# A change to a kernel

A Trainium2 kernel in raw Bass. Each change is traced through the code before it is run; then its result is given, and at the end why.

## The inputs

From the reference program:

~~~python
kernel_name = 'mk_flamingo_gated_d2_seqx_r8_5703f4'
~~~

The reference program's inputs, by name, type and shape:

~~~text
x: float32 [2, 512, 128]
ctx_768: float32 [2, 154, 96]
mask_BxS2_bk0: bool [2, 154]
g_xattn: float32 [2]
g_ffn: float32 [2]
L0_xattn_ln_x_g: float32 [96]
L0_xattn_ln_x_b: float32 [96]
L0_xattn_ln_l_g: float32 [128]
L0_xattn_ln_l_b: float32 [128]
L0_xattn_qn_g: float32 [64]
L0_xattn_kn_g: float32 [64]
L0_xattn_Wq: float32 [128, 128]
L0_xattn_Wkv: float32 [256, 96]
L0_xattn_Wlkv: float32 [256, 128]
L0_xattn_Wo: float32 [128, 128]
L0_xattn_bo: float32 [128]
L0_ffn_Wr: float32 [128, 8]
L0_ffn_Wg: float32 [8, 128, 512]
L0_ffn_Wu: float32 [8, 128, 512]
L0_ffn_Wd: float32 [8, 512, 128]
L1_xattn_wq: float32 [128, 128]
L1_xattn_bq: float32 [128]
L1_xattn_wk: float32 [96, 128]
L1_xattn_bk: float32 [128]
L1_xattn_wv: float32 [96, 128]
L1_xattn_bv: float32 [128]
L1_xattn_wo: float32 [128, 128]
L1_xattn_bo: float32 [128]
L1_ffn_Ws1: float32 [128, 512]
L1_ffn_bs1: float32 [512]
L1_ffn_Ws2: float32 [256, 128]
L1_ffn_bs2: float32 [128]
L1_ffn_We1: float32 [12, 128, 768]
L1_ffn_be1: float32 [12, 768]
L1_ffn_We2: float32 [12, 384, 128]
L1_ffn_be2: float32 [12, 128]
L1_ffn_Wr: float32 [128, 12]
L1_ffn_br: float32 [12]
~~~

## The kernel

This version passes the check below. Parts that the changes do not touch are left out, as marked.

~~~python
from contextlib import ExitStack
import concourse.bass as bass
from concourse import mybir
from concourse.alu_op_type import AluOpType as ALU
ACT = mybir.ActivationFunctionType
AX = mybir.AxisListType
F32 = mybir.dt.float32
F32R = mybir.dt.float32r
U8 = mybir.dt.uint8
I32 = mybir.dt.int32
P = 128
B, S, D = 2, 512, 128
T = B * S // P
TB = S // P
N = B * S
CK, DC = 154, 96
KR = CK - P
H0, HD0 = 2, 64
H1, HD1 = 16, 8
G1 = 4
E0, E1 = 8, 12
LN_EPS = 1e-5
RMS_EPS2 = 1e-16
TAU = 1.5
DEPTH_SCALE = 1.0 / 12 ** 0.5
BIG = 1e30
LO = 16
BANKS = 8
COLS = 512
class Layer:
    def __init__(self, experts, blocks, function, shared_blocks):
        self.experts, self.blocks, self.function = experts, blocks, function
        self.shared_blocks = shared_blocks
        self.pairs = experts // 2
        self.steps = 4 * blocks
        self.all_experts = experts + (1 if shared_blocks else 0)
    def place(self, s, last):
        if last and s >= self.steps and self.shared_blocks:
            r = s - self.steps
            return 4 + r // self.shared_blocks, r % self.shared_blocks, self.shared_blocks
        return s // self.blocks, s % self.blocks, self.blocks
    def last_steps(self):
        return self.steps + 2 * self.shared_blocks
def flamingo(nc, A, out):
    with ExitStack() as ctx:
        def sb(name, shape, dt=F32):
            return ctx.enter_context(nc.sbuf_tensor(name, shape, dt))
        def sem(name):
            return ctx.enter_context(nc.semaphore(name))
# ... lines 50 to 52 left out
        ident = sb("ident", [P, P])
        sel = sb("sel", [P, 13, P], F32R)
        rev = sb("rev", [P, 16])
        revi = sb("revi", [P, 16], I32)
        zero = sb("zero", [P, 1])
        half = sb("half", [P, 32])
        stats = sb("stats", [P, T, 6])
        mv = sb("mv", [P, T, 2])
        rstd = sb("rstd", [P, T])
        cstats = sb("cstats", [P, 4, 6])
        cmv = sb("cmv", [P, 4, 2])
        crstd = sb("crstd", [P, 4])
        ctx_rows = sb("ctx_rows", [P, 4, DC])
# ... lines 66 to 89 left out
        beT = sb("beT", [P, 76])
# ... lines 91 to 95 left out
        pad1 = sb("pad1", [P, 1])
# ... lines 97 to 115 left out
        biases = sb("biases", [P, 2, 6])
        selp = sb("selp", [P, 2, P], F32R)
        selpk = sb("selpk", [P, P], F32R)
        raw = sb("raw", [P, 2, 1536])
        wh = sb("wh", [P, 2, 1536], F32R)
        wl = sb("wl", [P, 2, 1536], F32R)
# ... lines 122 to 129 left out
        rcp = act_out
        ps = ctx.enter_context(nc.psum_tensor("ps", [P, BANKS, COLS], F32))
# ... lines 132 to 142 left out
        staged, turn_psum, turned_a, turned_v = (sem(n) for n in ("staged", "turn_psum", "turned_a", "turned_v"))
        kv_ready = sem("kv_ready")
        mx_psum, mx_used, zh_ready, zl_ready = (sem(n) for n in ("mx_psum", "mx_used", "zh_ready", "zl_ready"))
        q1_psum, kv1_psum, k1_staged, k1_psum, k1_ready, q1_staged, q1_turned = (
            sem(n) for n in ("q1_psum", "kv1_psum", "k1_staged", "k1_psum", "k1_ready", "q1_staged", "q1_turned"))
        q1_turn_psum, q1_full_psum, q1_full, mx1_psum, mx1_used, shift1_staged = (
            sem(n) for n in ("q1_turn_psum", "q1_full_psum", "q1_full", "mx1_psum", "mx1_used", "shift1_staged"))
        beT_psum, beT_ready, yinit_psum, y_init = (sem(n) for n in ("beT_psum", "beT_ready", "yinit_psum", "y_init"))
        shift_staged, shift_psum, shift_ready = sem("shift_staged"), sem("shift_psum"), sem("shift_ready")
        scores_ready, probs_ready, pv_done = sem("scores_ready"), sem("probs_ready"), sem("pv_done")
        oT_ready, o_psum, res_ready = sem("oT_ready"), sem("o_psum"), sem("res_ready")
        route_psum, gap_ready, e_ready, comb_staged, comb_psum, comb_ready = (
            sem(n) for n in ("route_psum", "gap_ready", "e_ready", "comb_staged", "comb_psum", "comb_ready"))
        y_turned, y_added, out_done = sem("y_turned"), sem("y_added"), sem("out_done")
        ffn_sem = [{n: sem(f"{n}_{i}") for n in (
            "w_in_a", "w_in_b", "w_high", "w_split", "g_ready", "u_ready", "act_ready", "hid_ready", "hh_ready",
            "hl_ready", "down_done", "y_used", "y_summed", "c_ready", "c_copied")} for i in range(2)]
        HEAD_START = {"hid_ready": 1, "hl_ready": 2, "down_done": 2, "y_used": 2, "c_copied": 2}
        LAYERS = [Layer(E0, 4, ACT.Silu, 0), Layer(E1, 3, ACT.Gelu, 2)]
        def bcast(ap, *shape):
            return ap.broadcast_to(list(shape))
        def linked(eng, link):
            count = [0]
            def do(ins, wait=True):
                count[0] += 1
                ins.then_inc(link, 1)
                if wait:
                    eng.wait_ge(link, count[0])
            return do
# ... lines 172 to 188 left out
        def _(sp):
# ... lines 190 to 218 left out
            def expert_loads(layer, e, b):
                into = ffn_sem[layer][("w_in_a", "w_in_b")[b]]
                w = LAYERS[layer].blocks * P
                if layer == 0:
                    srcs = [A["L0_ffn_Wg"][e, :, :].rearrange("a p n -> p (a n)"),
                            A["L0_ffn_Wu"][e, :, :].rearrange("a p n -> p (a n)")]
                    sp.dma_start(raw[:, b, 0:w], srcs[0]).then_inc(into, 16)
                    sp.dma_start(raw[:, b, w:2 * w], srcs[1]).then_inc(into, 16)
                    down = A["L0_ffn_Wd"][e, :, :]
                else:
                    sp.dma_start(raw[:, b, 0:2 * w], A["L1_ffn_We1"][e, :, :].rearrange("a p n -> p (a n)")).then_inc(into, 32)
                    down = A["L1_ffn_We2"][e, :, :]
                sp.dma_start(raw[:, b, 2 * w:3 * w].rearrange("p (c n) -> p c n", n=P),
                             down.rearrange("a (c p) n -> p (a c) n", p=P)).then_inc(into, 16)
            def layer_loads(layer):
                L, q = LAYERS[layer], ffn_sem[layer]
                if layer == 1:
                    sp.wait_ge(ffn_sem[0]["w_split"], E0)
                for b in range(2):
                    expert_loads(layer, slice(b, b + 1), b)
                with sp.Fori(1, L.pairs) as k:
                    for b in range(2):
                        sp.wait_ge(q["w_split"], 2 * k + b - 1)
                        expert_loads(layer, bass.ds(2 * k + b, 1), b)
            layer_loads(0)
# ... lines 244 to 259 left out
            layer_loads(1)
            sp.wait_ge(ffn_sem[1]["w_split"], E1 - 1)
            sp.dma_start(raw[:, 0, 0:4 * P], A["L1_ffn_Ws1"]).then_inc(ffn_sem[1]["w_in_a"], 32)
            sp.dma_start(raw[:, 0, 4 * P:6 * P].rearrange("p (c n) -> p c n", n=P),
                         A["L1_ffn_Ws2"].rearrange("(c p) n -> p c n", p=P)).then_inc(ffn_sem[1]["w_in_a"], 16)
            for m in range(2):
                sp.wait_ge(y_added, 2 + m + 1)
# ... lines 267 to 270 left out
        def turned_to0(i):
            if i < 4:
                h, c = divmod(i, 2)
                return q_s0[:, h, c * COLS:(c + 1) * COLS].rearrange("p (a k) -> p a k", a=4)
            if i < 12:
                part, b, h = (i - 4) // 4, (i - 4) // 2 % 2, (i - 4) % 2
                return k_a0[:, part, b, h, P:5 * P].rearrange("p (a k) -> p a k", a=4)
            part, packed = divmod(i - 12, 2)
            dst = k_b0[:, part, :, :, :] if packed else k_a0[:, part, :, :, 0:P]
            return dst
        def turned_from0(i, a):
            if i < 4:
                h, c = divmod(i, 2)
                return st_q0[:, 4 * c + a, h, :]
            if i < 12:
                part, b, h = (i - 4) // 4, (i - 4) // 2 % 2, (i - 4) % 2
                return st_k0[:, part, 4 * b + a, h, :]
            part, packed = divmod(i - 12, 2)
            b, h = divmod(a, 2)
            return st_c0[part][:, 2 * packed + b, h, :].bitcast(F32)
        def turned_bank0(i):
            shape = "p (a k) -> p a k" if i < 12 else "p (b h k) -> p b h k"
            return ps[:, i % 8, :].rearrange(shape, k=P, **({} if i < 12 else {"b": B}))
# ... lines 294 to 309 left out
                last.then_inc(mx1_psum, 1)
        @block.gpsimd
        def _(pool):
            do = linked(pool, pool_link)
            pool.memset(mcol8[:, :], 0).then_inc(const_ready, 1)
            pool.memset(zero[:, :], 0.0)
            pool.memset(half[:, :], -0.5).then_inc(const_ready, 1)
            do(pool.memset(ident[:, :], 0.0))
            pool.affine_select(out=ident[:, :], in_=ident[:, :], compare_op=ALU.not_equal, fill=1.0, base=0,
                               pattern=[[-1, P]], channel_multiplier=1).then_inc(const_ready, 1)
            pool.memset(comb_st[:, :, :], 0.0).then_inc(zeroed, 1)
            pool.memset(cT[:, 2:4, :], 0.0).then_inc(zeroed, 1)
            pool.memset(rT[:, 2:4, :], 0.0).then_inc(zeroed, 1)
# ... lines 323 to 325 left out
            def power(count, dst, exponents, x=None):
                pool.wait_ge(var_ready, count)
                pool.tensor_tensor(dst, dst if x is None else x, exponents, ALU.pow).then_inc(rstd_ready, 1)
            pool.wait_ge(const_ready, 3)
            power(1, crstd[:, :], half[:, 0:4])
# ... lines 331 to 345 left out
            last.then_inc(const_ready, 1)
            do(pool.iota(revi[:, :], pattern=[[-1, 16]], base=12, channel_multiplier=0))
            pool.tensor_copy(rev[:, :], revi[:, :]).then_inc(const_ready, 1)
            do(pool.memset(pad1[:, :], 0.0))
            for j in range(4):
                rows = pad1[32 * j:32 * j + 32, :]
                do(pool.affine_select(out=rows, in_=rows, compare_op=ALU.is_ge, fill=-BIG, base=KR - 1,
                                      pattern=[[0, 1]], channel_multiplier=-1))
            pool.memset(beR[:, :], 0.0).then_inc(const_ready, 1)
            pool.memset(be2[:, :], 0.0).then_inc(const_ready, 1)
            def ffn(layer, between):
                L, q = LAYERS[layer], ffn_sem[layer]
                width = 3 * L.blocks * P
                def split(e, k, b, w):
                    pool.wait_ge(q[("w_in_a", "w_in_b")[b]], 48 * (k + 1))
                    pool.tensor_tensor(wh[:, b, 0:w], raw[:, b, 0:w], zero[:, 0:1].broadcast_to([P, w]), ALU.add)\
                        .then_inc(q["w_high"], 1)
                    expert = slice(e, e + 1) if isinstance(e, int) else bass.ds(e, 1)
                    pool.tensor_copy(selp[:, b:b + 1, :], sel[:, expert, :])
                    if layer == 1:
                        cols = slice(6 * e, min(6 * e + 6, 76)) if isinstance(e, int) else bass.ds(6 * e, 6)
                        pool.tensor_copy(biases[:, b, 0:4 if isinstance(e, int) and e == E1 else 6], beT[:, cols])
                    pool.wait_ge(q["w_high"], e + 1)
                    pool.tensor_tensor(wl[:, b, 0:w], raw[:, b, 0:w], wh[:, b, 0:w].bitcast(F32),
                                       ALU.subtract).then_inc(q["w_split"], 1)
                def add_y(m, n):
                    pool.wait_ge(q["y_used"], m + 3)
                    pool.wait_ge(q["y_summed"], m + 1)
                    part = yT[:, n * COLS:(n + 1) * COLS]
                    pool.tensor_tensor(part, part, ytmp[:, n, :], ALU.add).then_inc(q["y_summed"], 1)
                if layer == 1:
                    pool.wait_ge(beT_ready, 1)
                    pool.wait_ge(ffn_sem[0]["down_done"], LAYERS[0].pairs * LAYERS[0].steps + 2)
                for e in range(2):
                    split(e, 0, e, width)
                between()
                with pool.Fori(0, L.pairs - 1) as k:
                    for b in range(2):
                        for n in range(2):
                            add_y(4 * k + 2 * b + n, n)
                        pool.wait_ge(q["down_done"], L.steps * k + (b + 1) * 2 * L.blocks + 2)
                        split(2 * k + 2 + b, k + 1, b, width)
                k = L.pairs - 1
                for b in range(2):
                    for n in range(2):
                        add_y(4 * k + 2 * b + n, n)
                    if b == 0 and L.shared_blocks:
                        pool.wait_ge(q["down_done"], L.steps * k + 2 * L.blocks + 2)
                        split(2 * k + 2, k + 1, 0, 3 * L.shared_blocks * P)
                if L.shared_blocks:
                    for n in range(2):
                        add_y(4 * k + 4 + n, n)
            def before_layer0():
                power(5, rstd[:, :], half[:, 0:T])
                do(pool.memset(yT[:, :], 0.0))
                pool.sem_inc(ffn_sem[0]["y_summed"], 2)
                pool.memset(stage[:, :], 0.0).then_inc(zeroed, 1)
                pool.memset(v_a[:, :], 0.0).then_inc(zeroed, 1)
                pool.memset(v_b[:, :], 0.0).then_inc(zeroed, 1)
                pool.memset(k_a[:, :].bitcast(F32), 0.0).then_inc(zeroed, 1)
            def before_layer1():
                power(7, rstd[:, :], half[:, 0:T])
                pool.wait_ge(y_init, 2)
                pool.sem_inc(ffn_sem[1]["y_summed"], 2)
            ffn(0, before_layer0)
            power(6, rstd[:, :], half[:, 0:T])
            ffn(1, before_layer1)
        @block.scalar
        def _(act):
            def copy(dst, src):
                return act.activation(dst, src, ACT.Copy)
            def ffn(layer):
                L, q = LAYERS[layer], ffn_sem[layer]
                def gate(k, s, last):
                    u, j, blocks = L.place(s, last)
                    g = L.steps * k + s
                    act.wait_ge(q["g_ready"], g + 1)
                    act.wait_ge(q["hid_ready"], max(g, 1) if isinstance(g, int) else g)
                    bias = 0.0
                    if layer == 1:
                        act.wait_ge(q["w_split"], 2 * k + u // 2 + 1)
                        bias = biases[:, (u // 2) % 2, blocks + j:blocks + j + 1]
                    act.activation(act_out[:, s % 2, :], ps[:, s % 2, :], L.function, bias=bias)\
                        .then_inc(q["act_ready"], 1)
                def high(k, s, last):
                    u, j, blocks = L.place(s, last)
                    g = L.steps * k + s
                    act.wait_ge(q["hid_ready"], g + 2)
                    act.wait_ge(q["down_done"], g + 1)
                    copy(hh[:, s % 2, :], ps[:, 2 + s % 4, :]).then_inc(q["hh_ready"], 1)
                    if j == 0:
                        m, n = 4 * k + u, u % 2
                        act.wait_ge(q["c_ready"], m + 1)
                        act.wait_ge(q["y_used"], m + 1)
                        copy(cbs[:, n, :], ps[:, 6 + n, :]).then_inc(q["c_copied"], 1)
                gate(0, 0, False)
                with act.Fori(0, L.pairs - 1) as k:
                    for s in range(L.steps):
                        gate(k, s + 1, False)
                        high(k, s, False)
                k = L.pairs - 1
                for s in range(L.last_steps()):
                    if s + 1 < L.last_steps():
                        gate(k, s + 1, True)
                    high(k, s, True)
            def exponentials(units, base, bias_of):
                for u in range(units):
                    act.wait_ge(scores_ready, base + u + 1)
                    if u >= 4:
                        act.wait_ge(pv_done, base + u - 3)
                    act.activation(probs[:, u % 4, :], ps[:, u % 4, :], ACT.Exp, bias=bias_of(u))\
                        .then_inc(probs_ready, 1)
            def turned_tokens(count, first_bank, parts):
                for m in range(2):
                    act.wait_ge(zT_psum, count + m + 1)
                    cols = slice(m * COLS, (m + 1) * COLS)
                    copy(zT[:, cols], ps[:, first_bank + m, :]).then_inc(zT_ready, 1)
                    if parts:
                        copy(zh[:, cols], ps[:, first_bank + m, :]).then_inc(zh_ready, 1)
            def gap_exponential(count):
                act.wait_ge(gap_ready, count)
                act.activation(small[:, 15, 0:T], small[:, 15, 0:T], ACT.Exp).then_inc(e_ready, 1)
            def combine_columns(count):
                for m in range(2):
                    act.wait_ge(comb_psum, count + m + 1)
                    copy(combT[:, m * COLS:(m + 1) * COLS], ps[:, 5 + m, :]).then_inc(comb_ready, 1)
            act.wait_ge(vec_in, N_VEC)
            act.activation(tg[:, :], gates[:, :], ACT.Tanh).then_inc(gate_ready, 1)
            act.wait_ge(wT_psum, 1)
            copy(wcat[:, :], ps[:, 2, 0:3 * P])
            copy(wkvT[:, :], ps[0:DC, 3, 0:2 * P])
            copy(woT[:, :], ps[:, 3, 2 * P:3 * P]).then_inc(wT_ready, 1)
            act.wait_ge(cT_psum, 1)
            act.wait_ge(zeroed, 3)
# ... lines 480 to 499 left out
            for t in range(T):
                act.wait_ge(proj_psum, t + 1)
                copy(qkv[:, t, :], ps[:, t % 4, 0:3 * P]).then_inc(proj_used, 1)
            act.wait_ge(zeroed, 7)
            act.wait_ge(proj_used, T)
# ... lines 505 to 515 left out
            for i in range(0, 16, 2):
                act.wait_ge(turn_psum, i + 1)
                copy(turned_to0(i), turned_bank0(i)).then_inc(turned_a, 1)
            for m in range(2):
                act.wait_ge(shift_psum, m + 1)
                copy(combT[:, m * COLS:(m + 1) * COLS], ps[:, m, :]).then_inc(shift_ready, 1)
            def bias0(u):
                b, r = divmod(u, 11)
                if r == 10:
                    return mcol[:, 2 + b:3 + b]
                return mcol[:, b:b + 1] if r % 5 == 0 else 0.0
            exponentials(22, 0, bias0)
            turned_tokens(2, 2, True)
            gap_exponential(1)
            combine_columns(0)
            ffn(0)
            act.wait_ge(beT_psum, 1)
            copy(beT[:, :], ps[:, 7, 0:76]).then_inc(beT_ready, 1)
            turned_tokens(4, 0, False)
            def queries(done, t):
                copy(q_s1[:, :, t * P:(t + 1) * P], ps[:, 6 if done is q1_turned else 7, :]
                     .rearrange("p (g k) -> p g k", g=G1)).then_inc(done, 1)
            for t in range(T + 1):
                if t < T:
                    act.wait_ge(q1_turn_psum, t + 1)
                    queries(q1_turned, t)
                if t >= 2:
                    act.wait_ge(q1_full_psum, t - 1)
                    queries(q1_full, t - 2)
            act.wait_ge(q1_full_psum, T)
            queries(q1_full, T - 1)
            exponentials(40, 22, lambda u: pad1[:, :] if u % 5 == 4 else 0.0)
            turned_tokens(6, 2, True)
            gap_exponential(2)
            combine_columns(2)
            for m in range(2):
                act.wait_ge(yinit_psum, m + 1)
                copy(yT[:, m * COLS:(m + 1) * COLS], ps[:, (4, 7)[m], :]).then_inc(y_init, 1)
            ffn(1)
        @block.tensor
        def _(pe):
            def turn(dst, src, rows=P):
                return pe.transpose(dst, src, ident[0:rows, 0:rows])
            def ffn(layer):
                L, q = LAYERS[layer], ffn_sem[layer]
                def up(k, s, last):
                    u, j, blocks = L.place(s, last)
                    g = L.steps * k + s
                    e, b, n = 2 * k + u // 2, (u // 2) % 2, u % 2
                    if j == 0 and n == 0:
                        pe.wait_ge(q["w_split"], e + 1)
                    if not isinstance(g, int) or g >= 2:
                        pe.wait_ge(q["act_ready"], g - 1)
                        pe.wait_ge(q["hl_ready"], g - 1)
                    cols = slice(n * COLS, (n + 1) * COLS)
                    for bank, at, done in ((s % 2, layer, "g_ready"), (2 + s % 4, 1 - layer, "u_ready")):
                        w = slice((at * blocks + j) * P, (at * blocks + j + 1) * P)
                        pe.matmul(ps[:, bank, :], wl[:, b, w], zh[:, cols], start=True, stop=False)
                        pe.matmul(ps[:, bank, :], wh[:, b, w], zl[:, cols], start=False, stop=False)
                        pe.matmul(ps[:, bank, :], wh[:, b, w], zh[:, cols], start=False, stop=True)\
                            .then_inc(q[done], 1)
                def spread(m, b, n):
                    pe.wait_ge(q["y_used"], m + 1)
                    pe.matmul(ps[:, 6 + n, :], selp[:, b, :], combT[:, n * COLS:(n + 1) * COLS],
                              start=True, stop=True).then_inc(q["c_ready"], 1)
                def down(k, s, last):
                    u, j, blocks = L.place(s, last)
                    g = L.steps * k + s
                    m, b, n = 4 * k + u, (u // 2) % 2, u % 2
                    if j == 0:
                        pe.wait_ge(q["c_copied"], m + 3)
                    pe.wait_ge(q["hh_ready"], g + 1)
                    pe.wait_ge(q["hl_ready"], g + 3)
                    w = slice((2 * blocks + j) * P, (2 * blocks + j + 1) * P)
                    bank = ps[:, 6 + n, :]
                    pe.matmul(bank, wl[:, b, w], hh[:, s % 2, :], start=(j == 0), stop=False)
                    pe.matmul(bank, wh[:, b, w], hl[:, s % 2, :], start=False, stop=False)
                    pe.matmul(bank, wh[:, b, w], hh[:, s % 2, :], start=False, stop=(j == blocks - 1))\
                        .then_inc(q["down_done"], 1)
                    if j == blocks - 1 and not (last and s + 1 == L.last_steps()):
                        spread(m + 1, ((u + 1) // 2) % 2, (u + 1) % 2)
                LEAD = 3
                for s in range(LEAD):
                    up(0, s, False)
                spread(0, 0, 0)
                with pe.Fori(0, L.pairs - 1) as k:
                    for s in range(L.steps):
                        up(k, s + LEAD, False)
                        down(k, s, False)
                k = L.pairs - 1
                for s in range(L.last_steps()):
                    if s + LEAD < L.last_steps():
                        up(k, s + LEAD, True)
                    down(k, s, True)
            def turn_tokens(index, first_bank):
                for t in range(T):
                    pe.wait_ge(z_ready, T * index + t + 1)
                    last = turn(ps[:, first_bank + t // 4, t % 4 * P:(t % 4 + 1) * P], z[:, t, :])
                    if t % 4 == 3:
                        last.then_inc(zT_psum, 1)
            def attend(units, base, scores, values):
                def score(u):
                    if u >= 4:
                        pe.wait_ge(probs_ready, base + u - 3)
                    scores(u, ps[:, u % 4, :]).then_inc(scores_ready, 1)
                score(0)
                score(1)
                for u in range(units):
                    if u + 2 < units:
                        score(u + 2)
                    pe.wait_ge(probs_ready, base + u + 1)
                    values(u, probs[:, u % 4, :]).then_inc(pv_done, 1)
            def project_out(layer, w):
                for t in range(T):
                    if t % 4 == 0:
                        pe.wait_ge(oT_ready, 4 * layer + 2 * (t // 4) + 2)
                    last = pe.matmul(ps[:, t // 4, t % 4 * P:(t % 4 + 1) * P], oT[:, t * P:(t + 1) * P], w,
                                     start=True, stop=True)
                    if t % 4 == 3:
                        last.then_inc(o_psum, 1)
            def route(layer, w, experts):
                pe.wait_ge(zT_ready, 4 + 4 * layer)
                for t in range(T):
                    last = pe.matmul(ps[:, 4, t * 16:t * 16 + experts], zT[:, t * P:(t + 1) * P], w,
                                     start=True, stop=True)
                last.then_inc(route_psum, 1)
            def turn_combine(layer):
                pe.wait_ge(comb_staged, layer + 1)
                for t in range(T):
                    last = turn(ps[:, 5 + t // 4, t % 4 * P:(t % 4 + 1) * P], comb_st[:, t, :])
                    if t % 4 == 3:
                        last.then_inc(comb_psum, 1)
            def before_experts(layer):
                pe.wait_ge(zh_ready, 2 * layer + 2)
                pe.wait_ge(zl_ready, 2 * layer + 2)
                pe.wait_ge(comb_ready, 2 * layer + 2)
            def turn_result(layer):
                q, units = ffn_sem[layer], 2 * LAYERS[layer].all_experts
                pe.wait_ge(q["y_summed"], units + 2)
                for t in range(T):
                    last = turn(ps[:, t // 4, t % 4 * P:(t % 4 + 1) * P], yT[:, t * P:(t + 1) * P])
                    if t % 4 == 3:
                        last.then_inc(y_turned, 1)
# ... lines 659 to 688 left out
            for i in range(16):
                pe.wait_ge(staged, 2 if i < 4 else 3)
                if i >= 8:
                    done = turned_v if i % 2 else turned_a
# ... lines 693 to 711 left out
            for t in range(T):
                last = turn(ps[:, t // 4, t % 4 * P:(t % 4 + 1) * P], comb_st[:, t, :])
                if t % 4 == 3:
                    last.then_inc(shift_psum, 1)
            def scores0(u, bank):
                b, r = divmod(u, 11)
                heads = (0, 1) if r == 10 else (r // 5,)
# ... lines 719 to 728 left out
            def values0(u, p):
                b, r = divmod(u, 11)
                if r < 10:
                    return pe.matmul(ps[:, 4 + 2 * b + r // 5, :], v_a0[:, 5 * b + r % 5, r // 5, :], p,
                                     start=(r % 5 == 0), stop=False, skip_group_check=True)
                for h in range(H0):
                    last = pe.matmul(ps[:, 4 + 2 * b + h, :], v_b0[:, b, h, :], p, start=False, stop=True,
                                     skip_group_check=True)
                return last
# ... lines 738 to 769 left out
            pe.wait_ge(k1_ready, 4)
            def turn_queries(t, bank, done):
                for g in range(G1):
                    last = turn(ps[:, bank, g * P:(g + 1) * P],
                                st_q1[:, t, 4 * g:4 * g + 4, :].rearrange("p h c -> p (h c)"))
                last.then_inc(done, 1)
            def full_queries(t):
                pe.wait_ge(shift1_staged, t + 1)
                if t >= 1:
                    pe.wait_ge(q1_full, t)
                turn_queries(t, 7, q1_full_psum)
# ... lines 781 to 791 left out
            full_queries(T - 1)
            def scores1(u, bank):
                b, r = divmod(u, 20)
                g, j = divmod(r, 5)
                k = k_b1[:, b, g, :] if j == 4 else k_a1[:, b, g, j, :]
                return pe.matmul(bank, k, q_s1[:, g, b * COLS:(b + 1) * COLS], start=True, stop=True)
            def values1(u, p):
                b, r = divmod(u, 20)
                g, j = divmod(r, 5)
                a, c = divmod(g, 2)
                if j == 4:
                    v = v_b1[:, b, a, c * P:(c + 1) * P]
                else:
                    v = v_a1[:, b, a, (4 * c + j) * P:(4 * c + j + 1) * P]
                return pe.matmul(ps[:, 4 + 2 * b + a, :], v, p, start=(c == 0 and j == 0), stop=(c == 1 and j == 4))
# ... lines 807 to 821 left out
        def _(dve):
            do = linked(dve, dve_link)
            def statistics(x, st, out_mv, parts):
                for i, (rows, m) in enumerate(parts):
                    do(dve.bn_stats(st[0:rows, m, :], x[0:rows, m, :]), i == len(parts) - 1)
                for i, (rows, m) in enumerate(parts):
                    do(dve.bn_aggr(out_mv[0:rows, m, :], st[0:rows, m, :]), i == len(parts) - 1)
            def normalize(index, twice=False):
                statistics(xres, stats, mv, [(P, t) for t in range(T)])
                var = mv[:, :, 1:2].rearrange("p t o -> p (t o)")
                a, c = (1 + LN_EPS, LN_EPS * LN_EPS) if twice else (1.0, LN_EPS)
                dve.tensor_scalar(rstd[:, :], var, a, c, ALU.mult, ALU.add).then_inc(var_ready, 1)
                dve.wait_ge(rstd_ready, (2, 5, 6, 7)[index])
                for t in range(T):
                    dve.tensor_scalar(z[:, t, :], xres[:, t, :], mv[:, t, 0:1], rstd[:, t:t + 1],
                                      ALU.subtract, ALU.mult).then_inc(z_ready, 1)
            def add_bias(index, bias):
                dve.wait_ge(gate_ready, 1)
                dve.wait_ge(z_ready, T * (index + 1))
                do(dve.scalar_tensor_tensor(out=xres[:, :, :], in0=bias.unsqueeze(1).broadcast_to([P, T, D]),
                                            scalar=tg[:, index // 2:index // 2 + 1], in1=xres[:, :, :],
                                            op0=ALU.mult, op1=ALU.add))
            def divide_by_sums(layer, units):
                for b in range(B):
                    dve.wait_ge(pv_done, 22 * layer + units * (b + 1))
                    for i in range(2):
                        bank = ps[:, 4 + 2 * b + i, :]
                        do(dve.reciprocal(rcp[0:64, i, :], bank[64:P, :]))
                        dve.tensor_tensor(oT[64 * i:64 * i + 64, b * COLS:(b + 1) * COLS], bank[0:64, :],
                                          rcp[0:64, i, :], ALU.mult).then_inc(oT_ready, 1)
            def add_attention(layer):
                for m in range(2):
                    dve.wait_ge(o_psum, 2 * layer + m + 1)
                    part = xres[:, 4 * m:4 * m + 4, :].rearrange("p t d -> p (t d)")
                    do(dve.scalar_tensor_tensor(out=part, in0=ps[:, m, :], scalar=tg[:, layer:layer + 1],
                                                in1=part, op0=ALU.mult, op1=ALU.add))
            def low_tokens(layer):
                for m in range(2):
                    dve.wait_ge(zh_ready, 2 * layer + m + 1)
                    cols = slice(m * COLS, (m + 1) * COLS)
                    dve.tensor_tensor(zl[:, cols], ps[:, 2 + m, :], zh[:, cols].bitcast(F32), ALU.subtract)\
                        .then_inc(zl_ready, 1)
            def choose(layer, experts):
                def v(i, n=experts):
                    return small[:, i, 0:T * n].rearrange("p (t e) -> p t e", t=T)
                def row(i):
                    return small[:, i, 0:T]
                def over(i, n=experts):
                    return small[:, i, 0:T].unsqueeze(2).broadcast_to([P, T, n])
# ... lines 871 to 879 left out
                for i, source in ((0, 0), (1, 5)):
# ... lines 881 to 885 left out
                    if i == 0:
                        do(dve.scalar_tensor_tensor(out=v(5), in0=v(1), scalar=-BIG, in1=v(0), op0=ALU.mult, op1=ALU.add))
                dve.tensor_tensor(row(15), row(14), row(13), ALU.subtract).then_inc(gap_ready, 1)
                dve.wait_ge(e_ready, layer + 1)
                do(dve.tensor_scalar(row(6), row(15), 1.0, None, ALU.add))
# ... lines 891 to 904 left out
            def ffn(layer):
                L, q = LAYERS[layer], ffn_sem[layer]
                def multiply(k, s, last):
                    bank = ps[:, 2 + s % 4, :]
                    u, j, blocks = L.place(s, last)
                    g = L.steps * k + s
                    dve.wait_ge(q["act_ready"], g + 1)
                    dve.wait_ge(q["u_ready"], g + 1)
                    if layer == 0:
                        ins = dve.tensor_tensor(bank, bank, act_out[:, s % 2, :], ALU.mult)
                    else:
                        ins = dve.scalar_tensor_tensor(
                            out=bank, in0=bank, scalar=biases[:, (u // 2) % 2, j:j + 1],
                            in1=act_out[:, s % 2, :], op0=ALU.add, op1=ALU.mult)
                    ins.then_inc(q["hid_ready"], 1)
                def low(k, s):
                    g = L.steps * k + s
                    dve.wait_ge(q["hid_ready"], g + 2)
                    dve.wait_ge(q["hh_ready"], g + 1)
                    dve.wait_ge(q["down_done"], g + 1)
                    dve.tensor_tensor(hl[:, s % 2, :], ps[:, 2 + s % 4, :], hh[:, s % 2, :].bitcast(F32),
                                      ALU.subtract).then_inc(q["hl_ready"], 1)
                def weigh(k, u, end):
                    m, n = 4 * k + u, u % 2
                    dve.wait_ge(q["down_done"], L.steps * k + end + 2)
                    dve.wait_ge(q["c_copied"], m + 3)
                    dve.wait_ge(q["y_summed"], m + 1)
                    dve.tensor_tensor(ytmp[:, n, :], ps[:, 6 + n, :], cbs[:, n, :], ALU.mult).then_inc(q["y_used"], 1)
                multiply(0, 0, False)
                multiply(0, 1, False)
                low(0, 0)
                with dve.Fori(0, L.pairs - 1) as k:
                    for s in range(1, L.steps + 1):
                        multiply(k, s + 1, False)
                        low(k, s)
                        if s % L.blocks == 0:
                            weigh(k, s // L.blocks - 1, s)
                k, total = L.pairs - 1, L.last_steps()
                for s in range(1, total + 1):
                    if s + 1 < total:
                        multiply(k, s + 1, True)
                    if s < total:
                        low(k, s)
                    u, j, blocks = L.place(s - 1, True)
                    if j == blocks - 1:
                        weigh(k, u, s)
            def add_result(layer):
                for m in range(2):
                    dve.wait_ge(y_turned, 2 * layer + m + 1)
                    part = xres[:, 4 * m:4 * m + 4, :].rearrange("p t d -> p (t d)")
                    dve.tensor_tensor(part, part, ps[:, m, :], ALU.add).then_inc(y_added, 1)
                dve.wait_ge(y_added, 2 * layer + 2)
            do(dve.memset(crstd[:, :], 1.0))
# ... lines 958 to 960 left out
            dve.tensor_scalar(crstd[0:KR, 2:4], cmv[0:KR, 2:4, 1:2].rearrange("p a o -> p (a o)"), LN_EPS, None,
                              ALU.add).then_inc(var_ready, 1)
            dve.wait_ge(rstd_ready, 1)
            for m in range(4):
                rows = slice(0, P if m < 2 else KR)
                dve.tensor_scalar(ctx_z[rows, m, :], ctx_rows[rows, m, :], cmv[rows, m, 0:1], crstd[rows, m:m + 1],
                                  ALU.subtract, ALU.mult).then_inc(cz_ready, 1)
            dve.wait_ge(x_in, 16)
            normalize(0, twice=True)
# ... lines 970 to 1021 left out
            for u in range(2 * T):
                t, h = divmod(u, 2)
                dve.wait_ge(mx_psum, u + 1)
                lat, con = ps[:, 2 * (u % 4), :], ps[:, 2 * (u % 4) + 1, 0:CK]
                do(dve.tensor_tensor(mtmp[:, u % 2, 0:CK], con, maskB[:, t // TB, :], ALU.add))
                do(dve.tensor_reduce(mx[:, t, 2 * h + 1:2 * h + 2], mtmp[:, u % 2, 0:CK], AX.X, ALU.max), False)
                dve.tensor_reduce(mx[:, t, 2 * h:2 * h + 1], lat, AX.X, ALU.max).then_inc(mx_used, 1)
            dve.wait_ge(mx_used, 2 * T)
            pair = mx[:, :, 0:4].rearrange("p t (h i) -> p t h i", h=H0)
            do(dve.tensor_reduce(small[:, 0, 0:2 * T].rearrange("p (t h) -> p t h", t=T), pair, AX.X, ALU.max))
            dve.wait_ge(zeroed, 1)
            dve.tensor_scalar(comb_st[:, :, 0:2].bitcast(F32R), small[:, 0, 0:2 * T].rearrange("p (t h) -> p t h", t=T),
                              -1.0, None, ALU.mult).then_inc(shift_staged, 1)
            divide_by_sums(0, 11)
            add_attention(0)
            normalize(1)
            low_tokens(0)
            choose(0, E0)
            ffn(0)
            add_result(0)
# ... lines 1042 to 1083 left out
            for i in range(4):
                dve.wait_ge(k1_psum, i + 1)
                bank = ps[:, (6, 7, 4, 5)[i], :].rearrange("p (g k) -> p g k", g=G1)
                if i >= 2:
                    dve.tensor_copy(k_b1[:, i - 2, :, :], bank).then_inc(k1_ready, 1)
                    continue
                for j in range(4):
# ... lines 1091 to 1093 left out
            for t in range(T):
                for g in range(G1 + 1):
                    dve.wait_ge(mx1_psum, 5 * t + g + 1)
                    if g < G1:
                        dve.tensor_reduce(mx[:, t, 4 * g:4 * g + 4], ps[:, g, :].rearrange("p (j k) -> p j k", j=4),
                                          AX.X, ALU.max).then_inc(mx1_used, 1)
                    else:
                        dve.tensor_reduce(mx[:, t, H1:2 * H1], ps[:, 4 + t % 2, :].rearrange("p (h k) -> p h k", h=H1)
                                          [:, :, 0:KR], AX.X, ALU.max).then_inc(mx1_used, 1)
                dve.wait_ge(mx1_used, 5 * t + 5)
                do(dve.tensor_tensor(small[:, t % 2, 0:H1], mx[:, t, 0:H1], mx[:, t, H1:2 * H1], ALU.max))
                dve.tensor_scalar(st_q1[:, t, :, 24:25].rearrange("p h o -> p (h o)").bitcast(F32R),
                                  small[:, t % 2, 0:H1], -1.0, None, ALU.mult).then_inc(shift1_staged, 1)
            divide_by_sums(1, 20)
            add_attention(1)
            normalize(3)
            low_tokens(1)
            choose(1, E1)
            ffn(1)
            add_result(1)
_INS = ["x", "ctx_768", "mask_BxS2_bk0", "g_xattn", "g_ffn", "L0_xattn_ln_x_g", "L0_xattn_ln_x_b",
# ... lines 1115 to 1119 left out
def kernel(**inputs):
# ... lines 1121 to 1125 left out
    for name in _INS:
        a = np.ascontiguousarray(inputs[name])
        arrays[f"in_{name}"] = a
        aps[name] = nc.dram_tensor(f"in_{name}", a.shape, mybir.dt.from_np(a.dtype), kind="ExternalInput").ap()
    out = nc.dram_tensor("out_x", (B, S, D), F32, kind="ExternalOutput").ap()
# ... lines 1131 to 1134 left out
~~~

## The check

Each version is built for the chip and then run in the instruction-level simulator with its race detector on. The run must end, and the outputs must be finite and agree with the reference within bounds. A version can fail by a data race, a semaphore race, a deadlock, NaN or inf, wrong values, a read of memory that it has not written, or a refusal by the build. The simulator fills memory that was never written with NaN and refuses most reads of bytes that still belong to an earlier tile.

## Change 1, to the kernel above

~~~diff
--- before.py
+++ after.py
@@ -56,6 +56,7 @@
         revi = sb("revi", [P, 16], I32)
         zero = sb("zero", [P, 1])
         half = sb("half", [P, 32])
+        minus = sb("minus", [P, 1])
         stats = sb("stats", [P, T, 6])
         mv = sb("mv", [P, T, 2])
         rstd = sb("rstd", [P, T])
@@ -150,12 +151,13 @@
         beT_psum, beT_ready, yinit_psum, y_init = (sem(n) for n in ("beT_psum", "beT_ready", "yinit_psum", "y_init"))
         shift_staged, shift_psum, shift_ready = sem("shift_staged"), sem("shift_psum"), sem("shift_ready")
         scores_ready, probs_ready, pv_done = sem("scores_ready"), sem("probs_ready"), sem("pv_done")
+        sums_ready, rcp_ready = sem("sums_ready"), sem("rcp_ready")
         oT_ready, o_psum, res_ready = sem("oT_ready"), sem("o_psum"), sem("res_ready")
         route_psum, gap_ready, e_ready, comb_staged, comb_psum, comb_ready = (
             sem(n) for n in ("route_psum", "gap_ready", "e_ready", "comb_staged", "comb_psum", "comb_ready"))
         y_turned, y_added, out_done = sem("y_turned"), sem("y_added"), sem("out_done")
         ffn_sem = [{n: sem(f"{n}_{i}") for n in (
-            "w_in_a", "w_in_b", "w_high", "w_split", "g_ready", "u_ready", "act_ready", "hid_ready", "hh_ready",
+            "w_in_a", "w_in_b", "w_high", "up_split", "w_split", "g_ready", "u_ready", "act_ready", "hid_ready", "hh_ready",
             "hl_ready", "down_done", "y_used", "y_summed", "c_ready", "c_copied")} for i in range(2)]
         HEAD_START = {"hid_ready": 1, "hl_ready": 2, "down_done": 2, "y_used": 2, "c_copied": 2}
         LAYERS = [Layer(E0, 4, ACT.Silu, 0), Layer(E1, 3, ACT.Gelu, 2)]
@@ -313,6 +315,7 @@
             do = linked(pool, pool_link)
             pool.memset(mcol8[:, :], 0).then_inc(const_ready, 1)
             pool.memset(zero[:, :], 0.0)
+            pool.memset(minus[:, :], -1.0)
             pool.memset(half[:, :], -0.5).then_inc(const_ready, 1)
             do(pool.memset(ident[:, :], 0.0))
             pool.affine_select(out=ident[:, :], in_=ident[:, :], compare_op=ALU.not_equal, fill=1.0, base=0,
@@ -353,20 +356,33 @@
                                       pattern=[[0, 1]], channel_multiplier=-1))
             pool.memset(beR[:, :], 0.0).then_inc(const_ready, 1)
             pool.memset(be2[:, :], 0.0).then_inc(const_ready, 1)
+            def reciprocals(layer):
+                for b in range(B):
+                    for i in range(2):
+                        pool.wait_ge(sums_ready, 4 * layer + 2 * b + i + 1)
+                        pool.tensor_tensor(rcp[0:64, i, :], rcp[0:64, i, :],
+                                           minus[0:64, 0:1].broadcast_to([64, COLS]), ALU.pow).then_inc(rcp_ready, 1)
             def ffn(layer, between):
                 L, q = LAYERS[layer], ffn_sem[layer]
-                width = 3 * L.blocks * P
-                def split(e, k, b, w):
+                def split_up(e, k, b, blocks):
+                    w = 2 * blocks * P
                     pool.wait_ge(q[("w_in_a", "w_in_b")[b]], 48 * (k + 1))
                     pool.tensor_tensor(wh[:, b, 0:w], raw[:, b, 0:w], zero[:, 0:1].broadcast_to([P, w]), ALU.add)\
                         .then_inc(q["w_high"], 1)
+                    if layer == 1:
+                        cols = slice(6 * e, 6 * e + 2 * blocks) if isinstance(e, int) else bass.ds(6 * e, 6)
+                        pool.tensor_copy(biases[:, b, 0:2 * blocks], beT[:, cols])
+                    pool.wait_ge(q["w_high"], 2 * e + 1)
+                    pool.tensor_tensor(wl[:, b, 0:w], raw[:, b, 0:w], wh[:, b, 0:w].bitcast(F32),
+                                       ALU.subtract).then_inc(q["up_split"], 1)
+                def split_down(e, b, blocks):
+                    cols = slice(2 * blocks * P, 3 * blocks * P)
+                    pool.tensor_tensor(wh[:, b, cols], raw[:, b, cols], zero[:, 0:1].broadcast_to([P, blocks * P]),
+                                       ALU.add).then_inc(q["w_high"], 1)
                     expert = slice(e, e + 1) if isinstance(e, int) else bass.ds(e, 1)
                     pool.tensor_copy(selp[:, b:b + 1, :], sel[:, expert, :])
-                    if layer == 1:
-                        cols = slice(6 * e, min(6 * e + 6, 76)) if isinstance(e, int) else bass.ds(6 * e, 6)
-                        pool.tensor_copy(biases[:, b, 0:4 if isinstance(e, int) and e == E1 else 6], beT[:, cols])
-                    pool.wait_ge(q["w_high"], e + 1)
-                    pool.tensor_tensor(wl[:, b, 0:w], raw[:, b, 0:w], wh[:, b, 0:w].bitcast(F32),
+                    pool.wait_ge(q["w_high"], 2 * e + 2)
+                    pool.tensor_tensor(wl[:, b, cols], raw[:, b, cols], wh[:, b, cols].bitcast(F32),
                                        ALU.subtract).then_inc(q["w_split"], 1)
                 def add_y(m, n):
                     pool.wait_ge(q["y_used"], m + 3)
@@ -377,25 +393,34 @@
                     pool.wait_ge(beT_ready, 1)
                     pool.wait_ge(ffn_sem[0]["down_done"], LAYERS[0].pairs * LAYERS[0].steps + 2)
                 for e in range(2):
-                    split(e, 0, e, width)
+                    split_up(e, 0, e, L.blocks)
+                    split_down(e, e, L.blocks)
                 between()
                 with pool.Fori(0, L.pairs - 1) as k:
                     for b in range(2):
+                        used = L.steps * k + (b + 1) * 2 * L.blocks
+                        pool.wait_ge(q["hid_ready"], used + 1)
+                        split_up(2 * k + 2 + b, k + 1, b, L.blocks)
                         for n in range(2):
                             add_y(4 * k + 2 * b + n, n)
-                        pool.wait_ge(q["down_done"], L.steps * k + (b + 1) * 2 * L.blocks + 2)
-                        split(2 * k + 2 + b, k + 1, b, width)
+                        pool.wait_ge(q["down_done"], used + 2)
+                        split_down(2 * k + 2 + b, b, L.blocks)
                 k = L.pairs - 1
                 for b in range(2):
+                    used = L.steps * k + (b + 1) * 2 * L.blocks
+                    if b == 0 and L.shared_blocks:
+                        pool.wait_ge(q["hid_ready"], used + 1)
+                        split_up(2 * k + 2, k + 1, 0, L.shared_blocks)
                     for n in range(2):
                         add_y(4 * k + 2 * b + n, n)
                     if b == 0 and L.shared_blocks:
-                        pool.wait_ge(q["down_done"], L.steps * k + 2 * L.blocks + 2)
-                        split(2 * k + 2, k + 1, 0, 3 * L.shared_blocks * P)
+                        pool.wait_ge(q["down_done"], used + 2)
+                        split_down(2 * k + 2, 0, L.shared_blocks)
                 if L.shared_blocks:
                     for n in range(2):
                         add_y(4 * k + 4 + n, n)
             def before_layer0():
+                reciprocals(0)
                 power(5, rstd[:, :], half[:, 0:T])
                 do(pool.memset(yT[:, :], 0.0))
                 pool.sem_inc(ffn_sem[0]["y_summed"], 2)
@@ -404,6 +429,7 @@
                 pool.memset(v_b[:, :], 0.0).then_inc(zeroed, 1)
                 pool.memset(k_a[:, :].bitcast(F32), 0.0).then_inc(zeroed, 1)
             def before_layer1():
+                reciprocals(1)
                 power(7, rstd[:, :], half[:, 0:T])
                 pool.wait_ge(y_init, 2)
                 pool.sem_inc(ffn_sem[1]["y_summed"], 2)
@@ -423,7 +449,7 @@
                     act.wait_ge(q["hid_ready"], max(g, 1) if isinstance(g, int) else g)
                     bias = 0.0
                     if layer == 1:
-                        act.wait_ge(q["w_split"], 2 * k + u // 2 + 1)
+                        act.wait_ge(q["up_split"], 2 * k + u // 2 + 1)
                         bias = biases[:, (u // 2) % 2, blocks + j:blocks + j + 1]
                     act.activation(act_out[:, s % 2, :], ps[:, s % 2, :], L.function, bias=bias)\
                         .then_inc(q["act_ready"], 1)
@@ -448,13 +474,22 @@
                     if s + 1 < L.last_steps():
                         gate(k, s + 1, True)
                     high(k, s, True)
-            def exponentials(units, base, bias_of):
+            def copy_sums(layer, b, units):
+                act.wait_ge(pv_done, 22 * layer + units * (b + 1))
+                for i in range(2):
+                    if b == 1:
+                        act.wait_ge(oT_ready, 4 * layer + i + 1)
+                    copy(rcp[0:64, i, :], ps[64:P, 4 + 2 * b + i, :]).then_inc(sums_ready, 1)
+            def exponentials(layer, units, base, bias_of):
                 for u in range(units):
+                    if u == units // 2 + 2:
+                        copy_sums(layer, 0, units // 2)
                     act.wait_ge(scores_ready, base + u + 1)
                     if u >= 4:
                         act.wait_ge(pv_done, base + u - 3)
                     act.activation(probs[:, u % 4, :], ps[:, u % 4, :], ACT.Exp, bias=bias_of(u))\
                         .then_inc(probs_ready, 1)
+                copy_sums(layer, 1, units // 2)
             def turned_tokens(count, first_bank, parts):
                 for m in range(2):
                     act.wait_ge(zT_psum, count + m + 1)
@@ -524,7 +559,7 @@
                 if r == 10:
                     return mcol[:, 2 + b:3 + b]
                 return mcol[:, b:b + 1] if r % 5 == 0 else 0.0
-            exponentials(22, 0, bias0)
+            exponentials(0, 22, 0, bias0)
             turned_tokens(2, 2, True)
             gap_exponential(1)
             combine_columns(0)
@@ -544,7 +579,7 @@
                     queries(q1_full, t - 2)
             act.wait_ge(q1_full_psum, T)
             queries(q1_full, T - 1)
-            exponentials(40, 22, lambda u: pad1[:, :] if u % 5 == 4 else 0.0)
+            exponentials(1, 40, 22, lambda u: pad1[:, :] if u % 5 == 4 else 0.0)
             turned_tokens(6, 2, True)
             gap_exponential(2)
             combine_columns(2)
@@ -563,7 +598,7 @@
                     g = L.steps * k + s
                     e, b, n = 2 * k + u // 2, (u // 2) % 2, u % 2
                     if j == 0 and n == 0:
-                        pe.wait_ge(q["w_split"], e + 1)
+                        pe.wait_ge(q["up_split"], e + 1)
                     if not isinstance(g, int) or g >= 2:
                         pe.wait_ge(q["act_ready"], g - 1)
                         pe.wait_ge(q["hl_ready"], g - 1)
@@ -574,7 +609,9 @@
                         pe.matmul(ps[:, bank, :], wh[:, b, w], zl[:, cols], start=False, stop=False)
                         pe.matmul(ps[:, bank, :], wh[:, b, w], zh[:, cols], start=False, stop=True)\
                             .then_inc(q[done], 1)
-                def spread(m, b, n):
+                def spread(m, e, b, n):
+                    if n == 0:
+                        pe.wait_ge(q["w_split"], e + 1)
                     pe.wait_ge(q["y_used"], m + 1)
                     pe.matmul(ps[:, 6 + n, :], selp[:, b, :], combT[:, n * COLS:(n + 1) * COLS],
                               start=True, stop=True).then_inc(q["c_ready"], 1)
@@ -593,11 +630,11 @@
                     pe.matmul(bank, wh[:, b, w], hh[:, s % 2, :], start=False, stop=(j == blocks - 1))\
                         .then_inc(q["down_done"], 1)
                     if j == blocks - 1 and not (last and s + 1 == L.last_steps()):
-                        spread(m + 1, ((u + 1) // 2) % 2, (u + 1) % 2)
+                        spread(m + 1, 2 * k + (u + 1) // 2, ((u + 1) // 2) % 2, (u + 1) % 2)
                 LEAD = 3
                 for s in range(LEAD):
                     up(0, s, False)
-                spread(0, 0, 0)
+                spread(0, 0, 0, 0)
                 with pe.Fori(0, L.pairs - 1) as k:
                     for s in range(L.steps):
                         up(k, s + LEAD, False)
@@ -841,12 +878,11 @@
                 do(dve.scalar_tensor_tensor(out=xres[:, :, :], in0=bias.unsqueeze(1).broadcast_to([P, T, D]),
                                             scalar=tg[:, index // 2:index // 2 + 1], in1=xres[:, :, :],
                                             op0=ALU.mult, op1=ALU.add))
-            def divide_by_sums(layer, units):
+            def divide_by_sums(layer):
                 for b in range(B):
-                    dve.wait_ge(pv_done, 22 * layer + units * (b + 1))
                     for i in range(2):
                         bank = ps[:, 4 + 2 * b + i, :]
-                        do(dve.reciprocal(rcp[0:64, i, :], bank[64:P, :]))
+                        dve.wait_ge(rcp_ready, 4 * layer + 2 * b + i + 1)
                         dve.tensor_tensor(oT[64 * i:64 * i + 64, b * COLS:(b + 1) * COLS], bank[0:64, :],
                                           rcp[0:64, i, :], ALU.mult).then_inc(oT_ready, 1)
             def add_attention(layer):
@@ -1032,7 +1068,7 @@
             dve.wait_ge(zeroed, 1)
             dve.tensor_scalar(comb_st[:, :, 0:2].bitcast(F32R), small[:, 0, 0:2 * T].rearrange("p (t h) -> p t h", t=T),
                               -1.0, None, ALU.mult).then_inc(shift_staged, 1)
-            divide_by_sums(0, 11)
+            divide_by_sums(0)
             add_attention(0)
             normalize(1)
             low_tokens(0)
@@ -1104,7 +1140,7 @@
                 do(dve.tensor_tensor(small[:, t % 2, 0:H1], mx[:, t, 0:H1], mx[:, t, H1:2 * H1], ALU.max))
                 dve.tensor_scalar(st_q1[:, t, :, 24:25].rearrange("p h o -> p (h o)").bitcast(F32R),
                                   small[:, t % 2, 0:H1], -1.0, None, ALU.mult).then_inc(shift1_staged, 1)
-            divide_by_sums(1, 20)
+            divide_by_sums(1)
             add_attention(1)
             normalize(3)
             low_tokens(1)
~~~

### Trace

1. The diff in order:
- `minus` [P,1]: new SBUF column, memset to -1.0 on Pool.
- New semaphores `sums_ready`, `rcp_ready`, and one `up_split` per layer.
- Pool gains `reciprocals`: rcp[0:64, i, :] ** -1 in place.
- `split` becomes `split_up` (gate/up columns, `biases`) and `split_down` (down columns, `selp`). `w_high` now rises twice per expert.
- In the Pool loops, `split_up` moves ahead of `add_y`, behind a `hid_ready` wait.
- `reciprocals` opens both `before_layer` functions.
- ACT: gate waits on `up_split`; `copy_sums` reads banks 4..7, rows 64..127, into rcp.
- PE: `up` waits on `up_split`; `spread` takes e and waits on `w_split` when n is 0.
- DVE: the reciprocal and its `pv_done` wait go; it waits on `rcp_ready`.

2. Is `minus` written before its first read? Its memset sits between those of `zero` and `half`. The `half` memset increments `const_ready`, and Pool waits `const_ready` 3 before any power. Writer and reader are both Pool, and each Q7 core serves its own 16 partitions. The first read is after both early splits, far past that wait. It holds 4 bytes per partition.

3. `w_high`: expert 0 up makes 1 (wait 2·0+1) and down makes 2 (wait 2). Expert 1 gives 3 and 4. A middle one, e=6, gives 13 and 14. The shared e=12 gives 25 and 26. Only Pool increments it, so every wait has exactly one set of increments behind it.

4. Column ranges. Layer 0 has blocks=4: up 0:1024, down 1024:1536. Layer 1 has blocks=3: up 0:768, down 768:1152. The shared expert has blocks=2: up 0:512, down 512:768. The old code split 0:3·blocks·P in one go, so the union is the same. `biases` for e=12 takes slice(72,76), width 4, into 0:4; the gate reads 2+j and multiply reads j. All of these are written.

5. May `split_up` overwrite wh/wl/biases of slot b while they are in use? `used = L.steps*k + (b+1)*2*L.blocks`; `hid_ready` starts at 1, so `used + 1` means multiply has finished for every g < used. Multiply g waited `u_ready` g+1 and `act_ready` g+1, and the gate waited `g_ready` g+1. All up matmuls and both bias reads of that expert are therefore complete. Layer 0, k=0, b=0: used=8, wait 9, multiplies 0..7. The down matmuls still running read 1024:1536, which is disjoint from 0:1024. For the shared expert, up 0:512 is disjoint from expert 10's down 768:1152, and its down 512:768 covers old up columns already released.

6. `split_down` waits `down_done` used+2; with the head start of 2 that means all downs below used. The last spread from `selp[:, b]` precedes the last of those downs on PE, whose matmuls complete in program order as the Trainium skill's TensorE page states. Raw: SP reloads after `w_split`, which follows both halves' reads on Pool. The load wait 48·(k+1) stands in `split_up` ahead of `split_down`; for e=12 it is 48·7, matching seven fills of slot 0.

7. Does anyone read down columns or `selp` before `w_split`? PE `spread(m, e, b, n)` with n=0 waits e+1. Calls: spread(0,0,0,0); after u=1, e=2k+1, b=1; after u=3, e=2k+2, b=0. In the last pair, u=3 gives e=12, a wait for 13, which `split_down(12)` supplies. The n=1 spread follows on the same expert, and the first down of each expert comes after its spread on PE.

8. Can moving `split_up` ahead of `add_y` close a cycle? Weigh m waits `y_summed` m+1, which is 2 initially and then 3+j after add_y(j); so weigh m needs add_y(m-2). For b=0, multiply used-1 is issued by DVE at s=2·blocks-2; only weigh(4k) precedes it, needing add_y(4k-2) from the previous trip. For b=1 it is issued at s=4·blocks-2, after weigh(4k+2), which needs add_y(4k), done in Pool's b=0 half. Weigh(4k+1) at s=2·blocks needs add_y(4k-1), also earlier. No add_y is required that Pool has yet to reach.

9. The PE side of the same cycle. `up` runs 3 ahead: the first up of expert 2k+2 is at s=steps-3 and needs `up_split` 2k+3, supplied in Pool's b=0 half, which depends on steps up to 2·blocks only. The spread for expert 2k+1 stands after down(2·blocks-1) of trip k. It needs `split_down(2k+1)`, which follows add_y(4k-1) and so weigh(4k-1) at DVE s=steps of trip k-1. Before that weigh, DVE does multiply(steps+1) and low(steps). These need ups of expert 2k, `high(steps)`, and down(steps-2), none of which sits behind the waiting spread. ACT's c_ready wait in that high needs spread(4k), whose w_split 2k+1 came in the b=0 half. The last pair asks for `hid_ready` 60+6+1=67, reachable in the same way.

10. Attention sums. Layer 0: at u=13 ACT waits `pv_done` 11. ACT has issued exponentials 0..12; PE's values(10) needs probs_ready 11 and score(12) needs 9, so it progresses. Layer 1: at u=22 the wait is 42, values 0..19, with probs 0..21 available. After the loop, ACT waits 22 or 62, both final totals.

11. Reuse of rcp. With b=0, sums 1,2 lead Pool to rcp_ready 1,2, then DVE to oT_ready 1,2. With b=1, ACT waits oT_ready 1 and 2, so slot i is free. Layer 1 uses 5..8, the waits being 4·1+… throughout. Layer 1's first ACT write to act_out follows layer 0's multiply reads: ACT has since waited `zT_psum` 5, which comes from DVE's later z_ready. Pool reaches `reciprocals` after two splits that do not depend on attention, and before power(5) or power(7), whose variance comes after DVE's division.

12. PSUM. ACT reads bank 4+2b+i, and DVE reads that bank only after rcp_ready for it, so never together. While ACT copies bank 5, DVE may read 4; PE by then writes 6 and 7. ACT bank 6 goes with DVE bank 5 at most. The removed DVE `pv_done` wait is carried through ACT, Pool and `rcp_ready`. PE next touches banks 0,1 in `project_out`, whose exponentials it has already waited for.

13. Legality and values. Pool touches only SBUF (rcp is act_out). The ACT copy from partition 64 to 0 keeps quadrant starts. Pool pow is already used for rstd. The sums were finite reciprocals before, so power -1 gives the same to fp32 rounding. Any other alias of act_out lies in left-out lines.

14. Weighing: the counts, ranges and cycles close. The riskiest access is `split_up` overwriting wh/wl while the same expert's downs still run, closed by `pool.wait_ge(q["hid_ready"], used + 1)` together with disjoint columns. Residual doubt lies in unseen aliases. The forecast is a pass.

Verdict before the run: it passes the check (chance of passing: 88 in 100).

### Result

The version passed the check.

## Why change 1 passed

A near version failed with a data race:

~~~text
RaceCondition: Serialization hazard (Pool instruction with Q7 core 4 reading SBUF partitions 64-79 then Pool instruction with Q7 core 0 reading SBUF partitions 64-79): the earlier instruction is Pool instruction #47 and engine Pool is only synchronized with Pool instructions through #45 when the current instruction issues; two Q7 cores both reading, or both writing, the same 16 SBUF partitions at the same time can corrupt data and hang the Pool engine (seen on trn2 hardware). Make the Pool engine wait for the earlier instruction's completion before it issues the current one.
Earlier instruction:
[cut]
~~~

From that version to this one:

~~~diff
--- before.py
+++ after.py
@@ -361,8 +361,6 @@
                     for i in range(2):
                         pool.wait_ge(sums_ready, 4 * layer + 2 * b + i + 1)
-                        if b == 1:
-                            pool.wait_ge(oT_ready, 4 * layer + i + 1)
-                        pool.tensor_tensor(rcp[0:64, i, :], rcp[64:P, i, :],
-                                           minus[64:P, 0:1].broadcast_to([64, COLS]), ALU.pow).then_inc(rcp_ready, 1)
+                        pool.tensor_tensor(rcp[0:64, i, :], rcp[0:64, i, :],
+                                           minus[0:64, 0:1].broadcast_to([64, COLS]), ALU.pow).then_inc(rcp_ready, 1)
             def ffn(layer, between):
                 L, q = LAYERS[layer], ffn_sem[layer]
@@ -481,6 +479,6 @@
                 for i in range(2):
                     if b == 1:
-                        act.wait_ge(rcp_ready, 4 * layer + i + 1)
-                    copy(rcp[64:P, i, :], ps[64:P, 4 + 2 * b + i, :]).then_inc(sums_ready, 1)
+                        act.wait_ge(oT_ready, 4 * layer + i + 1)
+                    copy(rcp[0:64, i, :], ps[64:P, 4 + 2 * b + i, :]).then_inc(sums_ready, 1)
             def exponentials(layer, units, base, bias_of):
                 for u in range(units):
~~~

The easiest place to break it is the first `pow` in `reciprocals`. On Pool it follows the full-height work of `split_down(1, 1, L.blocks)`, and nothing there waits for the last `ALU.subtract`. In the passing version every operand of that `pow` starts at partition 0: `rcp[0:64, i, :]` as input and output, and `minus[0:64, 0:1]`. Core 0 therefore reads 0-15 in both instructions, and each core keeps its own partitions. The ACT copy does the shift instead: `copy(rcp[0:64, i, :], ps[64:P, 4 + 2 * b + i, :])`.

The near version read `rcp[64:P, i, :]` and `minus[64:P, 0:1]`. Cores are counted from the operand's start, so core 0 then reads 64-79, where core 4 of a full-height instruction may still be reading. The message names exactly these cores and partitions, with #47 unfinished and Pool synchronized only through #45. #47 is likely that last subtract of the early splits; the message as printed does not name it. The deciding rule comes from the message: two Q7 cores must not both read the same 16 partitions at once. Its chip hazard is real on trn2.

The rest holds too: `pool.wait_ge(q["hid_ready"], used + 1)` with disjoint columns protects the early `split_up`, and `act.wait_ge(oT_ready, 4 * layer + i + 1)` protects the reuse of `rcp`. The passing version has not been run on a chip.

The trace in hindsight. The forecast was right. Steps 5 to 9 carried it, on the early overwrite and the possible cycles; recounted, the waits 9, 67, 13 and 48·7 hold, as do 11 and 42 in step 10. The gap is the core mapping: step 2 notes that each core serves its own 16 partitions, but only for the write and read of `minus`, and step 13 checks `reciprocals` for memory and value only. Neither compares the start partitions of the `pow` operands with those of the preceding splits, which is what separates this version from the near one. Step 13 leaves aliases of `act_out` to left-out lines; the simulator pass shows no fault from them there.

To carry over. When a change adds a Pool compute instruction on a partition slice, count the Q7 cores from each operand's start partition and compare them with the preceding Pool instructions not yet waited for, reads against reads included.
